# A change to a kernel

A Trainium2 kernel in raw Bass. Each change is traced through the code before it is run; then its result is given, and at the end why.

## The inputs

The reference program's inputs, by name, type and shape:

~~~text
x: float32 [6250, 256]
src: int32 [100000]
dst: int32 [100000]
L0_gnn_W: float32 [4, 64, 256]
L0_gnn_att: float32 [4, 128]
L0_mix_Wqkv: float32 [256, 768]
L0_mix_Wout: float32 [256, 256]
L0_mix_gamma: float32 [256]
L0_ffn_W_gat: float32 [256, 16]
L0_ffn_att_src: float32 [4, 4]
L0_ffn_att_dst: float32 [4, 4]
L0_ffn_b_gat: float32 [16]
L0_ffn_ln_gamma: float32 [16]
L0_ffn_ln_beta: float32 [16]
L0_ffn_W1: float32 [4, 256, 512]
L0_ffn_b1: float32 [4, 512]
L0_ffn_W2: float32 [4, 512, 256]
L0_ffn_b2: float32 [4, 256]
L0_ffn_edge_index: int32 [2, 131072]
~~~

## The kernel

This version passes the check below. Parts that the changes do not touch are left out, as marked.

~~~python
from contextlib import ExitStack
import concourse.bass as bass
from concourse import mybir
P = 128
N = 6250
NT = (N + P - 1) // P
NPAD = NT * P
LAST = N - (NT - 1) * P
D = 256
H = 4
EPS = 1e-5
NEG = -1.0e30
NOWHERE = 1 << 20
NS = NT + 1
MIX_HEADS, MIX_DIM = 8, 32
EXPERTS, HIDDEN = 4, 512
FFN_BLOCK = 7
Y_SLOTS = 3
# ... lines 19 to 24 stand in the diff
FP16 = mybir.dt.float16
I32 = mybir.dt.int32
ALU = mybir.AluOpType
ACT = mybir.ActivationFunctionType
AX = mybir.AxisListType.X
class Graph:
    def __init__(self, name, edges, width, chunk, cols, slope, sample, slots, passes):
        self.name, self.edges, self.width, self.chunk, self.cols, self.slope = name, edges, width, chunk, cols, slope
        self.sample, self.slots, self.passes = sample, slots, passes
        self.per_head = cols // H
        self.chunks = width // chunk
        self.row = cols + H
        self.state = cols + 2 * H
        assert width % chunk == 0 and self.chunks % slots == 0 and self.per_head % passes == 0 and P * width >= edges
GNN = Graph("gnn", 100000, 784, 14, 256, 0.01, 28, 4, 4)
FFN = Graph("ffn", 131072, 1024, 16, 16, 0.2, 32, 2, 1)
ROW_BITS, PART_BITS = 10, 7
assert FFN.width == 1 << ROW_BITS and P == 1 << PART_BITS
# ... lines 43 to 62 left out
def heads(ap, per_head):
    return ap.unsqueeze(2).to_broadcast([P, H, per_head])
class Kernel:
# ... lines 66 to 70 left out
    def sb(self, stack, name, shape, dt=F32):
        return stack.enter_context(self.nc.sbuf_tensor(f"{self.part}_{name}", list(shape), dt))
    def several(self, stack, name, *shapes):
        sizes = [1] * len(shapes)
        for n, shape in enumerate(shapes):
            for d in shape[1:]:
                sizes[n] *= d
        whole, at, views = self.sb(stack, name, [P, sum(sizes)]), 0, []
        for shape, size in zip(shapes, sizes):
            view = whole[0:shape[0], at:at + size]
            if len(shape) == 3:
                view = view.rearrange("p (a b) -> p a b", b=shape[2])
            elif len(shape) == 4:
                view = view.rearrange("p (a b c) -> p a b c", b=shape[2], c=shape[3])
            views.append(view)
            at += size
        return views
    def ps(self, stack, name, shape, dt=F32):
        return stack.enter_context(self.nc.psum_tensor(f"{self.part}_{name}", list(shape), dt))
    def sem(self, stack, name):
        sem = self.nc.alloc_semaphore(f"{self.part}_{name}")
        if stack not in self.sems:
            self.sems[stack] = []
            stack.callback(self.clear_sems, stack)
        self.sems[stack].append(sem)
        return sem
# ... lines 97 to 103 left out
    def setup(self):
# ... lines 105 to 113 left out
        self.ed = {name: rows[:, 0:NT, 1:1 + H] for name, rows in self.start_rows.items()}
# ... lines 115 to 129 left out
        with ExitStack() as here:
            lane_i = self.sb(here, "lane_i", [P, P], I32)
            tile_i, node_i = self.sb(here, "tile_i", [P, NS], I32), self.sb(here, "node_i", [P, NS], I32)
            counted = self.sem(here, "counted")
# ... lines 134 to 162 left out
    def search_parts(self, g, stack):
        S, B = g.width // g.sample, g.sample
# ... lines 165 to 173 left out
        (above_clear, first_made, samples_in, rise_ready, samples_made, at_block_ready, blocks_in, base_ready, shifted,
         taken, places_ready) = (self.sem(stack, f"{name}_{n}") for n in names)
# ... lines 176 to 180 left out
        class Steps:
# ... lines 182 to 189 left out
            def dve_first(dve, later):
# ... lines 191 to 194 left out
                dve.tensor_tensor(later[:, :, :], self.lane[:, :].unsqueeze(1).to_broadcast([P, NS, P]),
                                  bound[:, :].unsqueeze(2).to_broadcast([P, NS, P]), ALU.is_gt).then_inc(first_made, 1)
# ... lines 197 to 273 left out
    def kv_parts(self, stack):
# ... lines 275 to 277 left out
        v_ones, kv_made, kv_taken, pad_set = (self.sem(stack, n) for n in names)
        v_out = [self.sem(stack, f"v_out{s}") for s in range(VS)]
        xt, wqkv, K = self.xt_all, self.wqkv, self.X
        def columns(s):
            return v_row[:, s, :].rearrange("p (j c) -> p j c", j=2)
        class Steps:
            def dve_ones(dve):
                for s in range(VS):
                    ins = dve.memset(columns(s)[:, :, P:P + 1], 1.0)
                ins.then_inc(v_ones, 1)
            def dve_pad(dve):
                dve.memset(K[P - 32:P, NT - 1, :], NEG).then_inc(pad_set, 1)
# ... lines 290 to 304 left out
            def act_kv(act, t, made):
# ... lines 306 to 314 left out
                act.activation(K[0:rows, t, :], made[0:rows, t % 2, 0:D], ACT.Copy).then_inc(kv_taken, 1)
# ... lines 316 to 322 left out
    def sort_parts(self, stack):
        io = self.io
        W, HALF = FFN.width, FFN.width // 2
# ... lines 326 to 333 left out
        placed, loaded, ready, turned, back, sorted_ready, tables_out = \
            (self.sem(stack, f"sort_{n}") for n in ("placed", "loaded", "ready", "turned", "back", "sorted_ready", "tables_out"))
# ... lines 336 to 347 left out
        at, _ = turned_buffers()
        class Steps:
            sorted_at, banks = final, tp
            def sp_load(sp):
                sp.dma_start(keys[1][:, :].bitcast(I32), dst.rearrange("(p w) -> p w", w=W)).then_inc(loaded, 16)
                sp.dma_start(keys[0][:, :].bitcast(I32), src.rearrange("(p w) -> p w", w=W)).then_inc(loaded, 16)
# ... lines 354 to 362 left out
            def act_back(act, n):
                for h in range(2):
                    act.wait_ge(turned, n * 2 + h + 1)
                    act.activation(keys[1 - at[n]][:, half(h)], tp[:, h, :], ACT.Copy).then_inc(back, 1)
            def dve_stages(dve):
# ... lines 368 to 419 left out
                for k in range(ROW_BITS + 1, top + 1):
# ... lines 421 to 429 left out
                    for bit in bits_here:
                        if bit == bits_here[0] or bit == 0:
                            for h in range(2):
                                if bit == bits_here[0]:
                                    dve.wait_ge(back, (n - 1) * 2 + h + 1)
                                ins = compare(now, half(h), 1 << bit)
                                if bit == 0:
                                    ins.then_inc(ready, 1)
# ... lines 438 to 479 left out
    def project(self, kv, kv_done, parts, later):
# ... lines 481 to 485 left out
        with ExitStack() as here:
# ... lines 487 to 512 left out
            (padded, dst_in, dst_ready, samples_out, blocks_out, w_in, att_clear, w_turned, w_ready, zeroed, seg_clear, src_in,
             stats_made, root_made, norm_ready, xn_ready, turned, xt_ready, projected, z_evac, xt_out, starts_out, minus_set) = (self.sem(here, n) for n in names)
            x_in = [self.sem(here, f"x_in{g}") for g in range(LOADS)]
            z_out = [self.sem(here, f"z_out{s}") for s in range(ZS)]
# ... lines 517 to 545 left out
            def _(sp):
                sort.sp_load(sp)
                sp.wait_ge(padded, 1)
                sp.dma_start(dst_i[0:full, :], io["dst"][0:full * GNN.width].rearrange("(p w) -> p w", w=GNN.width)).then_inc(dst_in, 16)
                sp.dma_start(dst_i[full:full + 1, 0:GNN.edges - full * GNN.width],
                             io["dst"][full * GNN.width:GNN.edges].rearrange("(p w) -> p w", p=1)).then_inc(dst_in, 16)
# ... lines 552 to 576 left out
                for what, t in plan():
                    if what == "z":
# ... lines 579 to 586 left out
                        if t == 26:
                            sp.wait_ge(padded, 3)
                            sp.dma_start(self.edge_src["gnn"][0:full, 0:GNN.width],
                                         io["src"][0:full * GNN.width].rearrange("(p w) -> p w", w=GNN.width)).then_inc(src_in, 16)
                            sp.dma_start(self.edge_src["gnn"][full:full + 1, 0:GNN.edges - full * GNN.width],
                                         io["src"][full * GNN.width:GNN.edges].rearrange("(p w) -> p w", p=1)).then_inc(src_in, 16)
# ... lines 593 to 617 left out
            def _(pe):
# ... lines 619 to 627 left out
                pe.wait_ge(w_ready, 1)
# ... lines 629 to 659 left out
            def _(act):
# ... lines 661 to 668 left out
                def copy_turned(t):
                    act.wait_ge(turned, t + 1)
                    act.activation(xt[:, t, :, :].rearrange("p k n -> p (k n)"), tp[:, t % 2, 0:D], ACT.Copy).then_inc(xt_ready, 1)
                def copy_z(t):
# ... lines 673 to 676 left out
                    act.activation(self.ed["gnn"][:, t, :], pz[:, t % 2, D + H:D + 2 * H], ACT.Copy).then_inc(z_evac, 1)
# ... lines 678 to 690 left out
                for k in range(2):
                    act.activation(wz[:, k, 0:D], pz[:, k, 0:D], ACT.Copy)
                    ins = act.activation(wz[:, k, D:D + 2 * H], tp[:, k, 0:2 * H], ACT.Copy)
                ins.then_inc(w_ready, 1)
# ... lines 695 to 712 left out
            def _(dve):
# ... lines 714 to 717 left out
                dve.memset(minus[:, :], NEG).then_inc(minus_set, 1)
# ... lines 719 to 762 left out
                for k in stages:
                    if k == ROW_BITS + 1 and next(stages) == k:
# ... lines 765 to 768 left out
                        for u in range(GNN.slots):
                            dve.tensor_copy(parts.idx[:, u, :], self.edge_src["gnn"][:, u * GNN.chunk:(u + 1) * GNN.chunk]) \
                               .then_inc(parts.idx_ready, 1)
    def scatter_starts(self, g, pool, scattered, ready):
        bound = pool.to_reg(P * g.width - 1)
        for t in range(NT + 1):
            if t < NT:
                ready(t)
            pool.indirect_dma_start(
                out=self.seg_dram[g.name][:, :],
                out_offset=bass.IndirectOffsetOnAxis(ap=self.seg_at[g.name][:, t:t + 1], axis=0),
# ... lines 780 to 782 left out
    def starts_parts(self, g, mine, pa, pb):
        W = g.width
        ident, ones = self.ident, self.ones
        seg_dram = self.seg_dram[g.name]
        neg, ed, whole_neg = self.neg, self.ed_edge, self.whole_neg[g.name]
        (seg, same, last, chain, carry_in, lastt, ramp, row_at, until, joined, whole, diag, whole_row) = self.several(
            mine, "start_parts",
            [P, W, 1 + H],
            [P, W],
# ... lines 792 to 795 left out
            [P, W],
# ... lines 797 to 802 left out
        row_i = self.sb(mine, "row_i", [P, 1], I32)
        ramp_i = ramp[:, :].bitcast(I32)
        names = ("seg_loaded", "last_ready", "spread", "chained", "turned", "ramps", "carry_taken")
        seg_loaded, last_ready, spread, chained, turned, ramps, carry_taken = (self.sem(mine, n) for n in names)
        class Steps:
            done = carry_taken
            def pool_ramps(pool):
                pool.iota(ramp_i, pattern=[[1, W]], base=-W, channel_multiplier=0)
                pool.iota(row_i[:, :], pattern=[[0, 1]], base=W - 1, channel_multiplier=W).then_inc(ramps, 1)
            def sp_load(sp):
                sp.dma_start(seg[:, :, :].rearrange("p w c -> p (w c)"), seg_dram.rearrange("(p w) c -> p (w c)", w=W)) \
                  .then_inc(seg_loaded, 16)
            def sp_end(sp):
                sp.wait_ge(seg_loaded, 16)
            def dve_all(dve):
                dve.wait_ge(ramps, 1)
# ... lines 819 to 825 stand in the diff
                dve.tensor_scalar(whole[:, :], whole[:, :], -1.0, 1.0, ALU.mult, ALU.add)
                for h in range(H):
                    dve.tensor_tensor_scan(ed[:, h, :], same[:, :], seg[:, :, 1 + h], 0.0, ALU.mult, ALU.add)
                dve.drain()
                dve.tensor_copy(last[:, :], ed[:, :, W - 1])
                dve.tensor_scalar(whole_neg[:, :], whole[:, :], -NEG, NEG, ALU.mult, ALU.add)
                dve.tensor_scalar(diag[:, :], ident[:, :], whole[:, 0:1], None, ALU.mult)
                dve.drain()
                dve.sem_inc(last_ready, 1)
                dve.tensor_tensor(ramp[:, :], ramp[:, :], seg[:, :, 0], ALU.mult)
                dve.tensor_scalar(joined[:, :], seg[:, 0, 0:1], -1.0, 1.0, ALU.mult, ALU.add)
# ... lines 837 to 854 left out
                dve.drain()
                for h in range(H):
                    dve.tensor_tensor_scan(ed[:, h, :], same[:, :], seg[:, :, 1 + h], carry_in[:, h:h + 1], ALU.mult, ALU.add)
            def pe_last(pe):
                pe.wait_ge(last_ready, 1)
                pe.transpose(pa[0:H, :], last[:, :], ident[:, :])
                pe.matmul(pb[0:H, :], ones[:, 0:H], diag[:, :], start=True, stop=True).then_inc(spread, 1)
            def pe_chain(pe):
                pe.wait_ge(chained, 1)
# ... lines 864 to 870 stand in the diff
        ident, ones, K = self.ident, self.ones, self.X
        groups, GT, SLOTS = NT // 7, 4, 2
        loads = (NT + GT - 1) // GT
        with ExitStack() as mine:
            few = self.search_few(FFN)
            v_in = self.sb(mine, "v_in", [P, SLOTS, GT, V_ROW])
            pa, pb = self.ps(mine, "pa", [P, P]), self.ps(mine, "pb", [P, P])
            begun = self.starts_parts(GNN, mine, pa, pb)
            (km, kdiag, kmax, kcol, bmask, rden) = self.several(
                mine, "kmax_parts", [P, D], [P, 2, P], [P, D], [P, 2], [P, P], [P, 2])
            pkv, tp, spread = (self.ps(mine, n, [P, 2, 512]) for n in ("pkv", "tp", "spread"))
            banks = (tp[:, 0, :], tp[:, 1, :], spread[:, 0, :], spread[:, 1, :])
            names = ("km_ready", "k_turned", "k_diag", "k_spread", "shifted", "k_exp", "summed")
            km_ready, k_turned, k_diag, k_spread, shifted, k_exp, summed = (self.sem(mine, n) for n in names)
            v_back = [self.sem(mine, f"v_back{s}") for s in range(SLOTS)]
            block = mine.enter_context(nc.Block())
            @block.gpsimd
            def _(pool):
                begun.pool_ramps(pool)
                bound = pool.to_reg(NPAD - 1)
                for c in range(GATHERED_EARLY, GNN.slots):
                    kv.pool_done(pool, min(((c + 1) * GNN.chunk * GNN.row - 1) // D, NT - 1))
# ... lines 893 to 946 left out
            def _(dve):
# ... lines 948 to 954 left out
                dve.tensor_reduce(km[:, :], K[:, 0:kv_done, :].rearrange("p t c -> p c t"), AX, ALU.max)
                for t in range(kv_done, NT):
                    dve.drain()
                    kv.dve_taken(dve, t)
                    dve.tensor_tensor(km[:, :], km[:, :], K[:, t, :], ALU.max)
# ... lines 960 to 964 left out
                for k in range(2):
                    ins = dve.tensor_scalar(kdiag[:, k, :], ident[:, :], kcol[:, k:k + 1], None, ALU.mult)
                ins.then_inc(k_diag, 1)
# ... lines 968 to 970 left out
                for g in range(groups):
                    part = K[:, g * 7:(g + 1) * 7, :]
                    dve.tensor_tensor(part, part, kmax[:, :].unsqueeze(1).to_broadcast([P, 7, D]), ALU.subtract).then_inc(shifted, 1)
# ... lines 974 to 983 left out
    def gather_parts(self, g, stack, sems):
        class Parts:
            got = self.sb(stack, "got", [P, g.slots, g.chunk, g.row])
            idx = self.sb(stack, "idx", [P, g.slots, g.chunk], I32)
            idx_ready, gather_begun = self.sem(sems, "idx_ready"), self.sem(sems, "gather_begun")
            gathered = [self.sem(sems, f"gathered{s}") for s in range(g.slots)]
        return Parts
    def first_gathers(self, pool, parts, bound, c):
        pool.wait_ge(parts.idx_ready, c + 1)
        pool.sem_inc(parts.gather_begun, 1)
        for t in range(GNN.chunk):
            pool.indirect_dma_start(
                out=parts.got[:, c, t, :], out_offset=None, in_=self.row_dram["gnn"][:, :],
                in_offset=bass.IndirectOffsetOnAxis(ap=parts.idx[:, c, t:t + 1], axis=0),
                bounds_check=bound, oob_is_err=False).then_inc(parts.gathered[c], 16)
    def chunk_parts(self, g, stack, fin, finm, parts):
        W, T, C, R, S, K = g.width, g.chunk, g.cols, g.row, g.state, g.per_head
        Q, KQ, SLOTS = g.passes, g.per_head // g.passes, g.slots
# ... lines 1002 to 1010 stand in the diff
        if g is GNN:
            decays = self.ps(stack, "decays", [P, 2, 1024])
            r = [decays[:, s, 0:(RC + H) * (T + 1)].rearrange("p (c t) -> p c t", t=T + 1) for s in range(2)]
            w = self.ps(stack, "weights", [P, 512])[:, 0:H * T].rearrange("p (h t) -> p h t", t=T)
        else:
            (w,) = self.several(stack, "weights", [P, H, T])
            decays = self.sb(stack, "decays", [P, 2, RC + H, T + 1])
# ... lines 1018 to 1025 stand in the diff
        by_part = self.state_dram[g.name][0:P * W, :].rearrange("(p w) s -> p w s", w=W)
        def below(c, n):
# ... lines 1028 to 1033 stand in the diff
                if not first(i):
                    pool.wait_ge(weighed, c - (SLOTS - 1))
                    if g is GNN:
                        pool.wait_ge(last_weighed, c - (SLOTS - 1))
                pool.sem_inc(gather_begun, 1)
                for t in range(T):
                    pool.indirect_dma_start(
                        out=got[:, u, t, :], out_offset=None, in_=self.row_dram[g.name][:, :],
                        in_offset=bass.IndirectOffsetOnAxis(ap=idx[:, u, t:t + 1], axis=0),
                        bounds_check=bound, oob_is_err=False).then_inc(gathered[u], 16)
            def dve_start(dve):
# ... lines 1045 to 1075 stand in the diff
                act.activation(w[:, :, :], pm[:, :, :], ACT.Exp).then_inc(w_ready, 1)
                if not below(c, 2):
                    act.wait_ge(rows_ready, c - 1)
                act.activation(y[:, s, C:C + H, 1:T + 1], pm[:, :, :], ACT.Exp)
                for h in range(H):
# ... lines 1081 to 1103 stand in the diff
                if g is GNN:
                    dve.wait_ge(last_weighed, c + 1)
                if not first(c):
                    dve.wait_ge(carried, c)
                for q in range(Q):
                    a, b = q * RC, (q + 1) * RC + (H if q == Q - 1 else 0)
# ... lines 1110 to 1116 stand in the diff
            def act_rows(act, c, i, s):
                act.wait_ge(scanned, c + 1)
                if not first(i):
                    act.wait_ge(stored[s], i * 16)
                act.activation(rows[:, s, :, C + H:S].rearrange("p t h -> p h t"), m[:, s, :, 1:T + 1], ACT.Copy) \
                   .then_inc(m_taken, 1)
                if Q == 1:
                    act.activation(rows[:, s, :, 0:C + H].rearrange("p t c -> p c t"), y[:, s, :, 1:T + 1], ACT.Copy).then_inc(rows_ready, 1)
                    return
                act.activation(rows[:, s, :, C:C + H].rearrange("p t h -> p h t"), y[:, s, C:C + H, 1:T + 1], ACT.Copy)
                out = rows[:, s, :, 0:C].rearrange("p t (h q k) -> p q h k t", q=Q, k=KQ)
                for q in range(Q):
                    of_pass = y[:, s, q * RC:(q + 1) * RC, 1:T + 1].rearrange("p (h k) t -> p h k t", h=H)
                    ins = act.activation(out[:, q, :, :, :], of_pass, ACT.Copy)
                ins.then_inc(rows_ready, 1)
            def sp_store(sp, c, s):
                sp.wait_ge(rows_ready, c + 1)
                sp.dma_start(by_part[:, bass.ds(c * T, T), :], rows[:, s, :, :]).then_inc(stored[s], 16)
# ... lines 1135 to 1137 left out
            def dve_end(dve):
                dve.tensor_copy(fin[:, 0:C].rearrange("p (h q k) -> p q h k", q=Q, k=KQ), y[:, 1, 0:C, T].rearrange("p (q h k) -> p q h k", h=H, k=KQ))
                dve.tensor_copy(fin[:, C:C + H], y[:, 1, C:C + H, T])
                dve.tensor_copy(finm[:, :], m[:, 1, :, T])
        return Steps
    def carry(self, g, fin, finm, nodes=None, find=None):
        nc = self.nc
        C, S, K = g.cols, g.state, g.per_head
        ident, ones, whole_neg, state_dram = self.ident, self.ones, self.whole_neg[g.name], self.state_dram[g.name]
        with ExitStack() as mine:
            groups = [(a, min(a + P, C)) for a in range(0, C, P)] + [(C, C + H)]
            (mt, ms, wn_row, f0, f1, f1c, diag2, spread_w, acc, keep_row, run, table) = self.several(
                mine, "carry_parts",
# ... lines 1151 to 1162 left out
            ends, parts = self.several(mine, "mend_parts", [P, S], [P, 2, H])
# ... lines 1164 to 1167 left out
            (sel_made, diag_ready, spread, max_ready, f_ready, f_turned, fin_ready, fin_turned, run_ready, run_turned,
             ends_clear, ends_in, parts_ready, parts_exp, mended, ends_out) = (self.sem(mine, n) for n in names)
# ... lines 1170 to 1218 left out
            def _(dve):
# ... lines 1220 to 1234 left out
                dve.tensor_tensor(f0[:, :], f0[:, :], ms[:, 1:P + 1], ALU.subtract).then_inc(max_ready, 1)
# ... lines 1236 to 1275 left out
    def gnn_edges(self, fin, finm, parts, ctx, find):
        nc, io = self.nc, self.io
        ident = self.ident
        LAG = 7
        quads = GNN.chunks // 4
        assert quads * 4 == GNN.chunks and LAG + NT == GNN.chunks
        with ExitStack() as here:
            edge = self.chunk_parts(GNN, here, fin, finm, parts)
# ... lines 1284 to 1295 left out
            pq, pm = self.ps(here, "pq", [P, 512]), self.ps(here, "pm", [P, 512])
            names = ("w_in", "ctx_turned", "ctxt_ready", "cw_made", "cw_ready", "projected", "q_shifted", "q_exp",
                     "q_ready", "q_turned", "qt_ready", "mixed", "out_ready", "measured")
            (w_in, ctx_turned, ctxt_ready, cw_made, cw_ready, projected, q_shifted, q_exp,
             q_ready, q_turned, qt_ready, mixed, out_ready, measured) = (self.sem(here, n) for n in names)
            xt_in = [self.sem(here, f"xt_in{u}") for u in range(4)]
            mix_out = [self.sem(here, f"mix_out{s}") for s in range(2)]
# ... lines 1303 to 1311 left out
            def has(c, lag, last=NT - 1):
                return not isinstance(c, int) or 0 <= c - lag <= last
# ... lines 1314 to 1328 left out
            def _(sp):
                sp.dma_start(wq[:, :, :], io["L0_mix_Wqkv"][:, 0:D].rearrange("(k p) c -> p k c", p=P)).then_inc(w_in, 16)
                sp.dma_start(wout[:, :, :], io["L0_mix_Wout"].rearrange("(k p) c -> p k c", p=P)).then_inc(w_in, 16)
                def step(c, b, u, i):
# ... lines 1333 to 1340 left out
                    if has(c, LAG):
                        sp.wait_ge(measured, c - LAG + 1)
                        sp.dma_start(self.mix_dram[rows_of(c - LAG), :], out[:, 1 - s, :]).then_inc(mix_out[1 - s], 16)
# ... lines 1344 to 1349 left out
            def _(pe):
# ... lines 1351 to 1365 left out
                def tile(t, slot, loads, more):
# ... lines 1367 to 1373 left out
                    for j in range(2):
                        mm = pe.transpose(pm[:, j * P:(j + 1) * P], q[:, slot % 2, j * P:(j + 1) * P], ident[:, :])
                    mm.then_inc(q_turned, 1)
                    pe.wait_ge(qt_ready, t + 1)
                    for j in range(2):
                        mm = pe.matmul(pm[:, D:2 * D], qt[:, j * P:(j + 1) * P], cw[:, j, :], start=(j == 0), stop=(j == 1))
# ... lines 1380 to 1388 left out
            def _(act):
                def copy_turned(t):
# ... lines 1391 to 1393 left out
                    act.activation(qt[:, :], pm[:, 0:D], ACT.Copy).then_inc(qt_ready, 1)
                def copy_out(t, s, i):
# ... lines 1396 to 1398 left out
                    act.activation(out[:, s, 0:D], pm[:, D:2 * D], ACT.Copy).then_inc(out_ready, 1)
                def step(c, b, u, i):
                    s = u % 2
                    if has(c, LAG + 1):
                        copy_turned(c - LAG - 1)
                    edge.act_exps(act, c, u)
                    if has(c, LAG):
                        t = c - LAG
                        act.wait_ge(q_shifted, t + 1)
                        act.activation(q[:, 1 - s, :], q[:, 1 - s, :], ACT.Exp).then_inc(q_exp, 1)
                    edge.act_weigh(act, c, u)
                    if not first(c):
                        edge.act_carry(act, c, s)
                        edge.act_rows(act, c - 1, i - 1 if s == 0 else i, 1 - s)
                    if has(c, LAG + 1):
                        copy_out(c - LAG - 1, s, i - 4)
                    if isinstance(c, int) and c == LAG - 1:
                        act.wait_ge(ctx_turned, 1)
# ... lines 1417 to 1422 stand in the diff
                copy_out(NT - 1, 0, GNN.chunks // 2 - 4)
# ... lines 1424 to 1442 stand in the diff
                    if not (isinstance(t, int) and t < 2):
                        dve.wait_ge(mix_out[s], i * 16)
# ... lines 1445 to 1462 stand in the diff
    def node_loads(self, stack):
        io, G, X = self.io, 7, self.X
        groups = NT // G
        mix = self.sb(stack, "mix", [P, 2, G, D + 6])
        cleared = self.sem(stack, "cleared")
        x_in = [self.sem(stack, f"x_in{q}") for q in range(groups)]
        rows_in = [self.sem(stack, f"rows_in{s}") for s in range(2)]
        class Steps:
            rows, x_ready, rows_ready = mix, x_in, rows_in
# ... lines 1472 to 1475 left out
            def sp_first(sp):
                for q in range(groups):
                    a, tiles = q * G, (G if q < groups - 1 else G - 1)
                    if q < 2:
                        Steps.sp_rows(sp, q)
# ... lines 1481 to 1486 left out
        return Steps
    def nodes_and_rows(self, own, own_m, xt_all, find, nodes):
        nc, io = self.nc, self.io
        g = GNN
        C, S, K = g.cols, g.state, g.per_head
        F = FFN.cols
        G, XN = 7, 8
        groups = NT // G
        X, ident = self.X, self.ident
        with ExitStack() as here:
            st = self.sb(here, "st", [P, 2, G, S])
            mix, x_in, rows_in = nodes.rows, nodes.x_ready, nodes.rows_ready
            few = self.search_few(FFN)
            (ya, den, gamma, shift, scale, eps, std, mv, sums, mv_new, std_new, rstd) = self.several(
# ... lines 1501 to 1520 left out
            gamma_in, taken, eps_set, measured, root_made, scale_ready, levelled, mix_used, vars_ready, root_new = \
                (self.sem(here, n) for n in names)
            names = ("att_clear", "w_loaded", "w_turned", "wt_ready", "w_made", "w_ready", "xn_ready", "turned", "xt_ready",
                     "projected", "evac", "starts_out", "x_stored", "stored")
            (att_clear, w_loaded, w_turned, wt_ready, w_made, w_ready, xn_ready, turned, xt_ready, projected, evac, starts_out, x_stored, stored) = \
                (self.sem(here, n) for n in names)
            got = [self.sem(here, f"got{s}") for s in range(2)]
# ... lines 1528 to 1533 left out
            def _(sp):
# ... lines 1535 to 1541 left out
                def store(q):
                    a = q * G
                    sp.wait_ge(evac, a + G)
                    sp.dma_start(self.row_dram["ffn"][a * P:(a + G) * P, :].rearrange("(t p) c -> p t c", p=P),
                                 own[:, a:a + G, 0:FFN.row]).then_inc(stored, 16)
# ... lines 1547 to 1560 left out
            def _(pool):
                bound = pool.to_reg(P * g.width)
                for t in range(NT):
# ... lines 1564 to 1568 left out
                    pool.indirect_dma_start(out=st[:, q % 2, u, :], out_offset=None, in_=self.state_dram[g.name][:, :],
                                            in_offset=bass.IndirectOffsetOnAxis(ap=self.end_at[g.name][:, t:t + 1], axis=0),
                                            bounds_check=bound, oob_is_err=False).then_inc(got[q % 2], 16)
                pool.wait_ge(find.placed, 1)
                self.scatter_starts(FFN, pool, starts_out, lambda t: pool.wait_ge(evac, t + 1))
            @block.tensor
            def _(pe):
# ... lines 1576 to 1583 left out
                pe.wait_ge(w_ready, 1)
# ... lines 1585 to 1607 left out
            def _(act):
# ... lines 1609 to 1613 left out
                def level(q):
# ... lines 1615 to 1617 left out
                    for t in of_group(q):
                        ins = act.activation(mix[:, s, t % G, 0:D], mix[:, s, t % G, 0:D], ACT.Identity, bias=shift[:, t:t + 1], scale=scale[:, t:t + 1])
                    ins.then_inc(levelled, 1)
# ... lines 1621 to 1624 left out
                def copy_turned(t):
                    act.wait_ge(turned, t + 1)
                    act.activation(xt_all[:, :, cols(t)], tp[:, t % 2, 0:D].rearrange("p (k n) -> p k n", k=2), ACT.Copy).then_inc(xt_ready, 1)
                def copy_products(t):
                    act.wait_ge(projected, t + 1)
                    act.activation(own[:, t, :], pz[:, t % 2, 0:F + 2 * H], ACT.Copy)
                    act.activation(self.ed["ffn"][:, t, :], pz[:, t % 2, F + H:F + 2 * H], ACT.Copy).then_inc(evac, 1)
# ... lines 1632 to 1639 left out
                for k in range(2):
                    ins = act.activation(wt[:, k, :], tp[0:F, k, 0:P], ACT.Copy)
                ins.then_inc(wt_ready, 1)
                act.wait_ge(w_made, 1)
                for k in range(2):
                    ins = act.activation(w[:, k, F:F + 2 * H], pw[:, k * 2 * H:(k + 1) * 2 * H], ACT.Copy)
                ins.then_inc(w_ready, 1)
# ... lines 1647 to 1655 left out
            def _(dve):
# ... lines 1657 to 1665 left out
                def level(q):
# ... lines 1667 to 1670 left out
                    dve.scalar_tensor_tensor(shift[:, at], mv[:, at, 0], -1.0, scale[:, at], ALU.mult, ALU.mult).then_inc(scale_ready, 1)
# ... lines 1672 to 1686 left out
                for q in range(groups):
                    s, at = q % 2, slice(q * G, (q + 1) * G)
                    dve.wait_ge(got[s], (q // 2 + 1) * (16 * G))
# ... lines 1690 to 1693 left out
                    dve.tensor_tensor(by_head(ya[:, :, :]), by_head(st[:, s, :, 0:C]),
                                      den[:, :, :].unsqueeze(3).to_broadcast([P, G, H, K]), ALU.mult).then_inc(taken, 1)
# ... lines 1696 to 1713 left out
                    for u in range(G):
                        ins = dve.bn_aggr(mv_new[:, q * G + u, :], sums[:, u, :])
# ... lines 1716 to 1726 left out
    def ffn_and_experts(self, fin, finm, xt_all):
# ... lines 1728 to 1730 left out
        HALF = B * P // 2
# ... lines 1732 to 1735 left out
        with ExitStack() as here:
# ... lines 1737 to 1743 left out
            w_loaded, hid_made, hid_ready, out_made, out_used = (self.sem(here, n) for n in names)
            y_out = self.sem(here, "y_out")
            edge = self.chunk_parts(FFN, here, fin, finm, self.gather_parts(FFN, here, here))
# ... lines 1747 to 1767 left out
            def _(sp):
# ... lines 1769 to 1776 left out
                def step(b, e, q):
# ... lines 1778 to 1780 left out
                    sp.dma_start(by_tile[:, bass.ds(b * B, B), e, :], yrow[:, :, :]).then_inc(y_out, 16)
# ... lines 1782 to 1789 left out
            def _(pe):
                pe.wait_ge(w_loaded, 16 * EXPERTS * (3 + FT))
                def step(b, e, q):
                    for f in range(FT):
                        for half in range(2):
# ... lines 1795 to 1801 left out
                            for k in range(2):
                                mm = pe.matmul(ph[:, n % 4, 0:HALF], w1[:, e, k, f * P:(f + 1) * P],
                                               xt_all[:, k, bass.ds(b * (B * P) + half * HALF, HALF)],
# ... lines 1805 to 1819 left out
            def _(act):
                act.wait_ge(w_loaded, 16 * EXPERTS * (3 + FT))
                def chunk(c, i, s):
                    if not first(c):
                        edge.act_carry(act, c, s)
                    edge.act_exps(act, c, s)
                    edge.act_rows(act, c, i, s)
                def step(b, e, q):
                    chunk(q * 2, q, 0)
                    if not first_step(q, e):
                        act.wait_ge(out_made, q * B)
                    for f in range(FT):
                        for half in range(2):
                            n = f * 2 + half
                            act.wait_ge(hid_made, q * EH + (n + 1))
                            act.activation(hid[:, f, half * HALF:(half + 1) * HALF], ph[:, n % 4, 0:HALF],
                                           ACT.Gelu, bias=b1[:, e, f:f + 1]).then_inc(hid_ready, 1)
                    chunk(q * 2 + 1, q, 1)
# ... lines 1838 to 1843 stand in the diff
                def chunk(c, i, s):
                    edge.dve_logits(dve, c, i, s)
                    edge.dve_weigh(dve, c, s)
                    edge.dve_scan(dve, c, s)
                edge.dve_start(dve)
                begun.dve_all(dve)
                dve.drain()
                dve.wait_ge(w_loaded, 16 * EXPERTS * (3 + FT))
                def take(e, q, tiles):
                    for t in tiles:
                        dve.wait_ge(out_made, q * B + (t + 1))
                        dve.tensor_tensor(yrow[:, t, :], po[:, t % 4, 0:D], b2[:, e, :], ALU.add).then_inc(out_used, 1)
                def step(b, e, q):
                    chunk(q * 2, q, 0)
                    if not first_step(q, e):
                        dve.wait_ge(y_out, q * 16)
                    take(e, q, range(0, 3))
                    chunk(q * 2 + 1, q, 1)
                    take(e, q, range(3, B))
                def rest(i):
                    chunk(i * 2, i, 0)
                    chunk(i * 2 + 1, i, 1)
                walk(dve, step, rest)
                edge.dve_end(dve)
    def combine_buffers(self, stack):
        self.fin_x = self.sb(stack, "fin_x", [P, NT, D])
        self.fin_y = self.sb(stack, "fin_y", [P, Y_SLOTS, FFN_BLOCK, EXPERTS, D])
        self.fin_x_in = self.sem(stack, "fin_x_in")
        self.fin_y_in = [self.sem(stack, f"fin_y_in{s}") for s in range(Y_SLOTS)]
# ... lines 1873 to 1881 left out
    def finish(self, own_h, own_m, out):
        nc, io = self.nc, self.io
        g = FFN
        C, S, K = g.cols, g.state, g.per_head
        G = FFN_BLOCK
# ... lines 1887 to 1889 left out
        with ExitStack() as here:
# ... lines 1891 to 1893 left out
            (mstar, ya, yb, den) = self.several(
# ... lines 1895 to 1899 left out
            (par, agg, gate, sq, mean, var, std, eps, sc, rank, cmp, tops, is_top, ex, ws) = self.several(
# ... lines 1901 to 1920 left out
            shift_ready, exp_ready, par_in, var_ready, std_ready, diff_ready, ex_ready, ready, stored, \
                routed, spread, mixed_made, mixed_used = (self.sem(here, n) for n in names)
            got = [self.sem(here, f"got{q}") for q in range(groups)]
# ... lines 1924 to 1935 left out
            def _(pool):
                bound = pool.to_reg(P * g.width)
                for t in range(NT):
                    pool.indirect_dma_start(out=st[:, t, :], out_offset=None, in_=self.state_dram[g.name][:, :],
                                            in_offset=bass.IndirectOffsetOnAxis(ap=self.end_at[g.name][:, t:t + 1], axis=0),
                                            bounds_check=bound, oob_is_err=False).then_inc(got[t // G], 16)
# ... lines 1942 to 1956 left out
            def _(act):
                def spread_gates(b):
                    for n, u in enumerate(BY_PE):
                        if b >= 2:
                            act.wait_ge(mixed_made, (b - 2) * len(BY_PE) + n + 1)
                        for e in range(EXPERTS):
                            ins = act.activation(gates[:, b % 2, n, e, :], self.ident[:, :], ACT.Copy,
                                                 scale=gate[:, b * G + u, e:e + 1])
                        ins.then_inc(spread, 1)
                for part, (first_group, end) in enumerate(PARTS):
                    at = tiles(part)
                    for q in range(first_group, end):
                        act.wait_ge(shift_ready, q + 1)
                        flat = d[:, q % 2, :, :, :].rearrange("p a g h -> p (a g h)")
                        act.activation(flat, flat, ACT.Exp).then_inc(exp_ready, 1)
                    act.wait_ge(var_ready, part + 1)
                    act.activation(std[:, at], var[:, at], ACT.Sqrt, bias=eps[:, 0:1], scale=1.0 / C).then_inc(std_ready, 1)
# ... lines 1974 to 1987 left out
            def _(dve):
# ... lines 1989 to 1995 left out
                def shift(q):
                    at = slice(q * G, (q + 1) * G)
                    dve.wait_ge(got[q], 16 * G)
# ... lines 1999 to 2004 left out
                def merge(q):
                    at = slice(q * G, (q + 1) * G)
                    theirs, mine = d[:, q % 2, 0, :, :], d[:, q % 2, 1, :, :]
# ... lines 2008 to 2021 left out
                def route(part):
# ... lines 2023 to 2057 left out
                    dve.tensor_tensor(e, tp[:, 1, :], tp[:, 0, :], ALU.subtract).then_inc(diff_ready, 1)
# ... lines 2059 to 2066 left out
                def combine(b):
# ... lines 2068 to 2075 left out
                    for n, t in enumerate(BY_PE):
                        k = b * len(BY_PE) + n
                        dve.wait_ge(mixed_made, k + 1)
                        ins = dve.tensor_tensor(x[:, b * G + t, :], mixed[:, k % 4, 0:D], x[:, b * G + t, :], ALU.add)
                        ins.then_inc(mixed_used, 1)
# ... lines 2081 to 2173 left out
~~~

## The check

Each version is built for the chip and then run in the instruction-level simulator with its race detector on. The run must end, and the outputs must be finite and agree with the reference within bounds. A version can fail by a data race, a semaphore race, a deadlock, NaN or inf, wrong values, a read of memory that it has not written, or a refusal by the build. The simulator fills memory that was never written with NaN and refuses most reads of bytes that still belong to an earlier tile.

## Change 1, to the kernel above

~~~diff
--- before.py
+++ after.py
@@ -19,6 +19,7 @@
 V_ROW = 2 * (P + 1)
 KV_EARLY = 39
 GATHERED_EARLY = 2
+SHARED = 4
 BLOCKS_IN_KEYS, BLOCKS_IN_LOOP, BLOCKS_IN_CARRY = 8, 36, 48
 F32 = mybir.dt.float32
 BF16 = mybir.dt.bfloat16
@@ -819,7 +820,7 @@
                 dve.tensor_copy(ramp[:, :], ramp_i)
                 dve.tensor_copy(row_at[:, :], row_i[:, :])
                 dve.wait_ge(seg_loaded, 16)
-                dve.tensor_scalar(neg[:, :], seg[:, :, 0], NEG, None, ALU.mult)
+                dve.tensor_scalar(neg[:, 0:W], seg[:, :, 0], NEG, None, ALU.mult)
                 dve.tensor_scalar(same[:, :], seg[:, :, 0], -1.0, 1.0, ALU.mult, ALU.add)
                 dve.tensor_reduce(whole[:, :], seg[:, :, 0], AX, ALU.max)
                 dve.drain()
@@ -864,7 +865,7 @@
                 pe.transpose(pa[:, 0:H], chain[:, 0:P], ident[0:H, 0:H]).then_inc(turned, 1)
         return Steps
     def edge_tiles(self, g, stack):
-        self.neg = self.sb(stack, "neg", [P, g.width])
+        self.neg = self.sb(stack, "neg", [P, g.width + g.chunk])
         self.ed_edge = self.sb(stack, "ed_edge", [P, H, g.width])
     def key_context(self, kv, kv_done, stack, find, context, later, parts):
         nc = self.nc
@@ -1002,9 +1003,10 @@
         RC = H * KQ
         neg, ed, src = self.neg, self.ed_edge, self.edge_src[g.name]
         idx, got = parts.idx, parts.got
-        (e, m, dl, pm) = self.several(
+        (e, m, steps, dl, pm) = self.several(
             stack, "chunk_parts",
-            [P, H, T],
+            [P, H, T + 1],
+            [P, 2, H, T + 1],
             [P, 2, H, T + 1],
             [P, H, T + 1],
             [P, H, T])
@@ -1018,8 +1020,9 @@
             r = [decays[:, s, :, :] for s in range(2)]
         y = self.sb(stack, "y", [P, 2, C + H, T + 1])
         rows = self.sb(stack, "rows", [P, 2, T, S])
-        names = ("logits_ready", "w_ready", "r_ready", "weighed", "scanned", "carried", "m_taken", "rows_ready")
-        logits_ready, w_ready, r_ready, weighed, scanned, carried, m_taken, rows_ready = (self.sem(stack, n) for n in names)
+        names = ("neg_clear", "steps_ready", "logits_ready", "w_ready", "r_ready", "weighed", "scanned", "carried", "m_taken", "rows_ready")
+        neg_clear, steps_ready, logits_ready, w_ready, r_ready, weighed, scanned, carried, m_taken, rows_ready = \
+            (self.sem(stack, n) for n in names)
         idx_ready, gather_begun, gathered = parts.idx_ready, parts.gather_begun, parts.gathered
         last_weighed = self.sem(stack, "last_weighed")
         stored = [self.sem(stack, f"stored{s}") for s in range(2)]
@@ -1028,6 +1031,12 @@
             return isinstance(c, int) and c < n
         def of_head(h, s):
             return y[:, s, 0:C, 1:T + 1].rearrange("p (q h k) t -> p q h k t", h=H, k=KQ)[:, :, h, :, :]
+        def by_dve(h):
+            if g is FFN or h < H - 2:
+                return T
+            return T - SHARED if h == H - 2 else 0
+        def flat(ap):
+            return ap.rearrange("p h t -> p (h t)")
         class Steps:
             def pool_gather(pool, bound, c, i, u):
                 pool.wait_ge(idx_ready, c + 1)
@@ -1045,31 +1054,51 @@
                 if g is FFN:
                     for u in range(SLOTS):
                         dve.tensor_copy(idx[:, u, :], src[:, u * T:(u + 1) * T]).then_inc(idx_ready, 1)
+                dve.memset(neg[:, W:W + T], 0.0).then_inc(neg_clear, 1)
+                dve.memset(steps[:, :, :, 0:1], NEG)
                 dve.memset(m[:, 1, :, T:T + 1], NEG)
                 dve.memset(dl[:, :, 0:1], NEG)
                 dve.memset(y[:, 0, :, 0:1], 0.0)
                 dve.drain()
-            def dve_logits(dve, c, i, u):
-                at, s = bass.ds(c * T, T), u % 2
-                neg_h = neg[:, at].unsqueeze(1).to_broadcast([P, H, T])
+            def logits_sum(dve, c, i, u):
+                s = u % 2
                 dve.wait_ge(gathered[u], i * (16 * T) + 16 * T)
-                dve.tensor_tensor(e[:, :, :], got[:, u, :, C:C + H].rearrange("p t h -> p h t"), ed[:, :, at], ALU.add)
+                dve.tensor_tensor(e[:, :, 1:T + 1], got[:, u, :, C:C + H].rearrange("p t h -> p h t"), ed[:, :, bass.ds(c * T, T)], ALU.add)
+                dve.tensor_copy(e[:, :, 0:1], m[:, 1 - s, :, T:T + 1])
+            def logits_leaky(dve):
+                dve.scalar_tensor_tensor(e[:, :, 1:T + 1], e[:, :, 1:T + 1], g.slope, e[:, :, 1:T + 1], ALU.mult, ALU.max)
+            def logits_max(dve, c, u):
+                s = u % 2
                 if not below(c, 2):
                     dve.wait_ge(m_taken, c - 1)
-                dve.tensor_copy(m[:, s, :, 0:1], m[:, 1 - s, :, T:T + 1])
-                dve.drain()
-                dve.scalar_tensor_tensor(e[:, :, :], e[:, :, :], g.slope, e[:, :, :], ALU.mult, ALU.max)
-                dve.drain()
-                for h in range(H):
-                    dve.tensor_tensor_scan(m[:, s, h, 1:T + 1], neg[:, at], e[:, h, :], m[:, s, h, 0:1], ALU.add, ALU.max)
-                dve.drain()
+                dve.wait_ge(steps_ready, c + 1)
+                dve.tensor_tensor_scan(flat(m[:, s, :, :]), flat(steps[:, s, :, :]), flat(e[:, :, :]), 0.0, ALU.add, ALU.max)
+            def logits_shift(dve, c, u):
+                s = u % 2
                 if not first(c):
                     dve.wait_ge(r_ready, c)
-                dve.tensor_tensor(pm[:, :, :], e[:, :, :], m[:, s, :, 1:T + 1], ALU.subtract)
-                dve.tensor_tensor(dl[:, :, 1:T + 1], m[:, s, :, 0:T], neg_h, ALU.add)
-                dve.drain()
+                dve.tensor_tensor(pm[:, :, :], e[:, :, 1:T + 1], m[:, s, :, 1:T + 1], ALU.subtract)
+                dve.tensor_tensor(dl[:, :, 1:T + 1], m[:, s, :, 0:T], steps[:, s, :, 1:T + 1], ALU.add)
+            def logits_out(dve, c, u):
+                s = u % 2
                 dve.tensor_tensor(dl[:, :, 1:T + 1], dl[:, :, 1:T + 1], m[:, s, :, 1:T + 1], ALU.subtract) \
                    .then_inc(logits_ready, 1)
+            def dve_logits(dve, c, i, u):
+                Steps.logits_sum(dve, c, i, u)
+                dve.drain()
+                Steps.logits_leaky(dve)
+                dve.drain()
+                Steps.logits_max(dve, c, u)
+                dve.drain()
+                Steps.logits_shift(dve, c, u)
+                dve.drain()
+                Steps.logits_out(dve, c, u)
+            def act_steps(act, c, s):
+                act.activation(steps[:, s, :, 1:T + 1], neg[:, bass.ds(c * T, T)].unsqueeze(1).to_broadcast([P, H, T]), ACT.Copy) \
+                   .then_inc(steps_ready, 1)
+            def act_first(act):
+                act.wait_ge(neg_clear, 1)
+                Steps.act_steps(act, 0, 0)
             def act_exps(act, c, u):
                 s = u % 2
                 act.wait_ge(logits_ready, c + 1)
@@ -1081,23 +1110,28 @@
                     act.activation(r[s][:, h * KQ:(h + 1) * KQ, :], dl[:, h, :].unsqueeze(1).to_broadcast([P, KQ, T + 1]), ACT.Exp)
                 act.activation(r[s][:, RC:RC + H, :], dl[:, :, :], ACT.Exp).then_inc(r_ready, 1)
                 act.activation(idx[:, u, :], src[:, bass.ds((c + SLOTS) * T, T)], ACT.Copy).then_inc(idx_ready, 1)
+                Steps.act_steps(act, c + 1, 1 - s)
             def dve_weigh(dve, c, u):
                 s = u % 2
                 if not below(c, 2):
                     dve.wait_ge(rows_ready, c - 1)
                 dve.wait_ge(w_ready, c + 1)
                 for h in range(H - 1 if g is GNN else H):
-                    mine = got[:, u, :, h * K:(h + 1) * K]
-                    ins = dve.tensor_tensor(of_head(h, s).rearrange("p q k t -> p t q k"), mine.rearrange("p t (q k) -> p t q k", q=Q),
-                                            w[:, h, :].unsqueeze(2).unsqueeze(3).to_broadcast([P, T, Q, KQ]), ALU.mult)
+                    n = by_dve(h)
+                    mine = got[:, u, 0:n, h * K:(h + 1) * K]
+                    ins = dve.tensor_tensor(of_head(h, s)[:, :, :, 0:n].rearrange("p q k t -> p t q k"),
+                                            mine.rearrange("p t (q k) -> p t q k", q=Q),
+                                            w[:, h, 0:n].unsqueeze(2).unsqueeze(3).to_broadcast([P, n, Q, KQ]), ALU.mult)
                 ins.then_inc(weighed, 1)
-                dve.drain()
+                if g is FFN:
+                    dve.drain()
             def act_weigh(act, c, u):
-                s, h = u % 2, H - 1
+                s = u % 2
                 act.wait_ge(r_ready, c + 1)
-                for t in range(T):
-                    ins = act.activation(of_head(h, s)[:, :, :, t], got[:, u, t, h * K:(h + 1) * K].rearrange("p (q k) -> p q k", q=Q),
-                                         ACT.Copy, scale=y[:, s, C + h, t + 1:t + 2])
+                for h in range(H):
+                    for t in range(by_dve(h), T):
+                        ins = act.activation(of_head(h, s)[:, :, :, t], got[:, u, t, h * K:(h + 1) * K].rearrange("p (q k) -> p q k", q=Q),
+                                             ACT.Copy, scale=y[:, s, C + h, t + 1:t + 2])
                 ins.then_inc(last_weighed, 1)
             def dve_scan(dve, c, s):
                 dve.wait_ge(r_ready, c + 1)
@@ -1110,7 +1144,8 @@
                     some = y[:, s, a:b, :].rearrange("p c t -> p (c t)")
                     ins = dve.tensor_tensor_scan(some, r[s][:, 0:b - a, :].rearrange("p c t -> p (c t)"), some, 0.0, ALU.mult, ALU.add)
                 ins.then_inc(scanned, 1)
-                dve.drain()
+                if g is FFN:
+                    dve.drain()
             def act_carry(act, c, s):
                 act.wait_ge(scanned, c)
                 act.activation(y[:, s, :, 0:1], y[:, 1 - s, :, T:T + 1], ACT.Copy).then_inc(carried, 1)
@@ -1417,6 +1452,7 @@
                         act.activation(ctxt[:, :, :].rearrange("p j c -> p (j c)"), pq[:, 0:D], ACT.Copy).then_inc(ctxt_ready, 1)
                         act.wait_ge(cw_made, 1)
                         act.activation(cw[:, :, :].rearrange("p j c -> p (j c)"), pm[:, :], ACT.Copy).then_inc(cw_ready, 1)
+                edge.act_first(act)
                 in_quads(act, 3, quads, step)
                 copy_turned(NT - 1)
                 edge.act_rows(act, GNN.chunks - 1, GNN.chunks // 2 - 1, 1)
@@ -1424,19 +1460,19 @@
             @block.vector
             def _(dve):
                 edge.dve_start(dve)
-                def shift_q(t, s):
+                def q_max(t):
                     dve.wait_ge(projected, t + 1)
                     dve.tensor_reduce(mx[:, :], by_head(pq[:, 0:D]), AX, ALU.max)
-                    dve.drain()
+                def q_shift(t, s):
                     if not (isinstance(t, int) and t < 2):
                         dve.wait_ge(q_turned, t - 1)
                     dve.tensor_tensor(by_head(q[:, s, :]), by_head(pq[:, 0:D]), each(mx[:, :]), ALU.subtract).then_inc(q_shifted, 1)
-                def normalise_q(t, s):
+                def q_sum(t, s):
                     dve.wait_ge(q_exp, t + 1)
                     dve.tensor_reduce(sm[:, :], by_head(q[:, s, :]), AX, ALU.add)
-                    dve.drain()
+                def q_share():
                     dve.reciprocal(sm[:, :], sm[:, :])
-                    dve.drain()
+                def q_norm(s):
                     dve.tensor_tensor(by_head(q[:, s, :]), by_head(q[:, s, :]), each(sm[:, :]), ALU.mult).then_inc(q_ready, 1)
                 def measure(t, s, i):
                     dve.wait_ge(out_ready, t + 1)
@@ -1445,18 +1481,38 @@
                     dve.bn_stats(out[:, s, D:D + 6], out[:, s, 0:D]).then_inc(measured, 1)
                 def step(c, b, u, i):
                     s = u % 2
-                    edge.dve_logits(dve, c, b, u)
+                    edge.logits_sum(dve, c, b, u)
+                    if has(c, LAG + 1):
+                        q_sum(c - LAG - 1, s)
+                    dve.drain()
+                    edge.logits_leaky(dve)
+                    if has(c, LAG + 1):
+                        q_share()
+                    dve.drain()
+                    edge.logits_max(dve, c, u)
+                    if has(c, LAG + 1):
+                        q_norm(s)
                     if has(c, LAG):
-                        shift_q(c - LAG, 1 - s)
+                        q_max(c - LAG)
+                    dve.drain()
+                    edge.logits_shift(dve, c, u)
+                    if has(c, LAG):
+                        q_shift(c - LAG, 1 - s)
+                    dve.drain()
+                    edge.logits_out(dve, c, u)
                     if not first(c):
                         edge.dve_scan(dve, c - 1, 1 - s)
                     edge.dve_weigh(dve, c, u)
-                    if has(c, LAG):
-                        normalise_q(c - LAG, 1 - s)
                     if has(c, LAG + 2):
                         measure(c - LAG - 2, 1 - s, i - 5 if s == 0 else i - 4)
                 in_quads(dve, 3, quads, step)
+                q_sum(NT - 1, 0)
+                dve.drain()
+                q_share()
+                dve.drain()
+                q_norm(0)
                 edge.dve_scan(dve, GNN.chunks - 1, 1)
+                dve.drain()
                 edge.dve_end(dve)
                 measure(NT - 2, 1, (NT - 2) // 2)
                 measure(NT - 1, 0, (NT - 1) // 2)
@@ -1838,6 +1894,7 @@
                 def rest(i):
                     chunk(i * 2, i, 0)
                     chunk(i * 2 + 1, i, 1)
+                edge.act_first(act)
                 walk(act, step, rest)
             @block.vector
             def _(dve):
~~~

### Trace

1. The hunks, in order.
   - A constant `SHARED = 4` is added.
   - `dve_all` writes `neg[:, 0:W]` instead of the whole tile.
   - `edge_tiles` widens `neg` by one chunk.
   - `chunk_parts` widens `e` to T+1 and adds `steps` [P, 2, H, T+1].
   - Semaphores `neg_clear` and `steps_ready` are added, with helpers `by_dve` and `flat`.
   - `dve_start` gains memsets of the `neg` pad and of column 0 of `steps`.
   - `dve_logits` is split into five parts, with one flat scan over all heads. `act_steps` and `act_first` are new, and `act_exps` ends with `act_steps(c + 1, 1 - s)`.
   - `dve_weigh` and `act_weigh` divide the heads with `by_dve`. Drains in `dve_weigh` and `dve_scan` stay for FFN only.
   - The GNN ACT and DVE programs call `act_first` and interleave the five parts with the q work.
   - The FFN ACT program calls `edge.act_first(act)` before `walk`.

2. Sizes. For GNN, W=784 and T=14, so `neg` has 798 columns. `act_steps` at c=55 reads chunk 56, columns 784 to 797, which is the pad. For FFN, W=1024 and T=16, and chunk 64 reads columns 1024 to 1039. Both stay in bounds. The growth is under 2 KiB per partition.

3. The flat scan. Does the state of one head leak into the next? Column 0 of each head in `steps` is NEG and `e[:, :, 0]` is the previous m. The state there is max(old + NEG, previous m). With old a few units this gives the previous m. At c=0, `m[:, 1, :, T]` is NEG, so head 0 gives max(0 + NEG, NEG) = NEG, and later heads give the same. Column 0 of m is therefore the previous m, as the removed copy made it. The other columns compute max(state + neg, e), as before. The values hold and stay far from fp32 overflow.

4. Slots of `steps`. ACT writes slot 1-s for c+1 inside `act_exps(c)`, after `act.wait_ge(logits_ready, c + 1)`. The last DVE readers of slot 1-s are the scan and shift of chunk c-1, which precede `logits_out(c)` across drains. The DVE wait `steps_ready >= c + 1` is met by one increment from `act_first` plus one per earlier `act_exps`. For c=0 the count is 1; for c=30 it is 31; for c=55 it is 56. The memset of column 0 and ACT's columns 1 to T are disjoint, and `dve.drain()` follows the memset.

5. Drains removed on the GNN path. `dve_weigh(c)` writes y slot s, and `dve_scan(c)` runs in step c+1 after four drains. `dve_scan(c-1)` and `dve_weigh(c)` touch different slots. Column T of y is read by ACT after `scanned`. At the end, `dve_scan(55)` follows two drains, and a new `dve.drain()` stands before `dve_end`. Nothing is left open here.

6. The division of heads. `by_dve` gives 14, 14, 10, 0 for GNN heads 0 to 3. DVE covers t below n and ACT covers the rest; together they write every column once. ACT reads `y[:, s, C + h, t + 1]`, its own exponentials, after `act.wait_ge(r_ready, c + 1)`. The scan waits on `last_weighed` c+1, and its own `weighed` writes are older on DVE. Gather reuse of `got` waits on both semaphores. The copy with a per-partition scale is the form the old line had.

7. The q pipeline in GNN. In step c DVE runs `q_sum(c - 8)`, which needs `q_exp` from ACT's step c-1. `q_norm(s)` fits, since (c-8) % 2 = s. ACT's `copy_turned(c - 8)` opens step c and needs `q_norm(c - 8)` through PE. On DVE that comes after `logits_max(c)`, whose waits are `steps_ready` c+1 and `m_taken` c-1, both supplied by ACT's step c-1. `logits_shift(c)` needs `r_ready` c, also from step c-1. No cycle shows. `q_shift(c - 7)` uses slot 1-s and waits for `q_turned` t-1, which frees tile t-2. The last tile, 48, is shifted at c=55 and normalised after the loop in slot 0. PE's interleaving is partly left out, but this order gives it `q_ready` of t-1 before it gives `q_shifted` of t. `mx` and `sm` each have a drain between writer and reader.

8. Who writes `neg` before `act_first` reads it? In GNN the columns 0 to W-1 come from `begun.dve_all` of `starts_parts(GNN, ...)`, created in `key_context`, whose own `nc.Block()` stands apart from `gnn_edges`. Only the pad is written in the GNN edge block, and `neg_clear` covers it.

9. The same question for FFN. The DVE program runs:
   `edge.dve_start(dve)`
   `begun.dve_all(dve)`
   `dve.drain()`
   `dve.wait_ge(w_loaded, 16 * EXPERTS * (3 + FT))`.
   `dve_start` holds `dve.memset(neg[:, W:W + T], 0.0).then_inc(neg_clear, 1)`. So `neg_clear` reaches 1 when the pad is cleared, before `dve_all` starts. `dve_all` then waits `ramps` and `seg_loaded` and only then executes `dve.tensor_scalar(neg[:, 0:W], ...)`.

10. The ACT program of that block is `act.wait_ge(w_loaded, ...)`, the definitions, `edge.act_first(act)` and `walk`. `act_first` waits `neg_clear >= 1` and then reads `neg[:, bass.ds(0, 16)]`. Those 16 columns lie in the range that `dve_all` writes later. Could `w_loaded` order the two? It is incremented by weight loads, and DVE waits for it after `dve_all`, so nothing in that DVE wait signals ACT. The SP lines that issue the loads are left out; no printed line makes them follow the write of `neg`. Before the change ACT's first access depending on `neg` came through `logits_ready`, which DVE raises only after `dve_all`. The new read bypasses that edge.

11. Do later chunks share this? `act_steps(1, 1)` runs in `act_exps(0)` after `logits_ready` 1, which follows `dve_all`. Only chunk 0 is unprotected. No later wait repairs it: `steps_ready` orders ACT before DVE's scan, not DVE's write before ACT's read. The Trainium overview says the engines are independent instruction streams synchronized only through semaphores, so position in the block counts for nothing.

12. Ranking. The FFN read in `act_first` against the write `neg[:, 0:W]` is unordered on the printed lines whatever the timing. If ACT happens to be early it would read stale or unwritten bytes and spoil chunk 0's steps. If the weights land late, the values come out right but the detector still sees a pair with no ordering. The GNN phase looks clean. The forecast is a data race on `neg` in the FFN block.

Verdict before the run: it fails with a data race (chance of passing: 8 in 100).

### Result

The version failed with a data race.

~~~text
RaceCondition: Single-core race (core 0)
READ(edges_ffn_neg) without proper synchronization with prior op WRITE(edges_ffn_neg) which is DVE instruction #2086, but this READ is only synchronized with DVE instructions through #2079.
Prior Instruction I-8477 : DVE TensorScalarPtr wait:S[stage2_seg_loaded]>=16 out=[dt.float32@edges_ffn_neg_set:[[1040, 128], [1, 1024]]] in=[dt.float32@stage2_start_parts_set:[[7693, 128], [5, 1024]], -1000000000000000000000000000000] op0=AluOpType.mult reverse0=False op1=AluOpType.bypass reverse1=False apply_transpose=False is_tensor_scalar_addr=False is_scalar_tensor_tensor=False is_tensor_tensor_scan=False negate_second_output=False 
Current Instruction I-7899 : ACT Activation wait:S[stage2_neg_clear]>=1 out=[dt.float32@stage2_chunk_parts_set+205:[[472, 128], [17, 4], [1, 16]]] in=[dt.float32@edges_ffn_neg_set:[[1040, 128], [0, 4], [1, 16]], 0, 1, 0] func=ActivationFunctionType.Copy  update:S[stage2_steps_ready]++1
~~~

## Trying a fix

Steps 9 and 10 found this fault: ACT I-7899 waits only for `stage2_neg_clear` 1, covering DVE through #2079, while I-8477 (#2086) writes `edges_ffn_neg`. A repair can raise `neg_clear` after `dve_all`; moving only the pad memset leaves the index copies early.

~~~diff
--- before.py
+++ after.py
@@ -1055,5 +1055,4 @@
                     for u in range(SLOTS):
                         dve.tensor_copy(idx[:, u, :], src[:, u * T:(u + 1) * T]).then_inc(idx_ready, 1)
-                dve.memset(neg[:, W:W + T], 0.0).then_inc(neg_clear, 1)
                 dve.memset(steps[:, :, :, 0:1], NEG)
                 dve.memset(m[:, 1, :, T:T + 1], NEG)
@@ -1061,4 +1060,6 @@
                 dve.memset(y[:, 0, :, 0:1], 0.0)
                 dve.drain()
+            def dve_neg_end(dve):
+                dve.memset(neg[:, W:W + T], 0.0).then_inc(neg_clear, 1)
             def logits_sum(dve, c, i, u):
                 s = u % 2
@@ -1461,4 +1462,5 @@
             def _(dve):
                 edge.dve_start(dve)
+                edge.dve_neg_end(dve)
                 def q_max(t):
                     dve.wait_ge(projected, t + 1)
@@ -1905,4 +1907,5 @@
                 edge.dve_start(dve)
                 begun.dve_all(dve)
+                edge.dve_neg_end(dve)
                 dve.drain()
                 dve.wait_ge(w_loaded, 16 * EXPERTS * (3 + FT))
~~~

In FFN the pad memset now follows the write of `neg[:, 0:W]` on DVE, so its increment covers both. The count stays 1 per phase and no space is added. ACT waits longer, but `dve_all` waits for nothing in ACT's printed program, so no cycle shows. GNN keeps its order. The remaining risk is a second fault in the new chunk pipeline that this race hid, chiefly around left-out lines. Chance of passing: 87 in 100.

The patched version passed the check.

The pass confirms that `neg_clear`, raised once `dve_all` has written `neg`, orders the first ACT read, and that no second fault shows in the simulator; the patched version was not run on a chip. The patch cures the fault: `dve_all` drains between that write and the moved memset. Raising `neg_clear` after the whole of `dve_all` is more than a repair must do: an increment inside `dve_all`, ordered after the write of `neg[:, 0:W]`, would also cover the read. The patch therefore also gives up the overlap of ACT's chunk 0 copy with the part of `dve_all` that follows that write. In GNN the pad memset now comes after the other memsets and the drain of `dve_start`, not before them; columns 0 to W-1 are still written in the earlier block. That hunk is needed because `dve_start` no longer raises `neg_clear`, and it was not tested alone.

## Why change 1 failed

A wait covers only what is ordered before the increments that it counts; the code and the message carry this rule, and the Trainium skill's overview says that engines synchronize only through semaphores. Before the change, ACT reached data made from `neg` only behind `logits_ready`. On a chip, chunk 0 could take stale values if the weights arrived early; if they arrived late, the values would happen to be right.

The trace in hindsight. Steps 9 and 10 decided it, and they hold. Step 10 rested partly on the left-out SP loads; the message settles that `w_loaded` did not order the read after the write. Step 7 left part of PE's interleaving unread, and step 8 leans on the separate blocks. The patched version keeps the GNN loop order, the flat scan, the head division and the removed drains, and it passed, so those doubts close for the simulator only. The trace named no second fault, and the run showed none.

To carry over. When another engine gains a read of a buffer filled in two parts, check that the write of every part it reads is ordered before the read, by the semaphore it waits on or by another chain, in every block that shares the helper; here the GNN order was safe and the FFN order was not.
